# A change to a kernel

A Trainium2 kernel in raw Bass. Each change is traced through the code before it is run; then its result is given, and at the end why.

## The inputs

From the reference program:

~~~python
kernel_name = 'mk_audio_tower_d1_tok_audfeat1024_r4_a3ce44'
~~~

The reference program's inputs, by name, type and shape:

~~~text
x: float32 [64, 2, 4096]
L0_tok_W_embed: float32 [32, 2, 7]
L0_tok_b_embed: float32 [32]
L0_tok_W_proj: float32 [128, 512, 1]
L0_tok_b_proj: float32 [128]
L0_attn_W_in: float32 [256, 1024]
L0_attn_conv_w: float32 [512, 1, 4]
L0_attn_conv_b: float32 [512]
L0_attn_W_xproj: float32 [512, 33]
L0_attn_w_dt: float32 [512]
L0_attn_b_dt: float32 [512]
L0_attn_A_log: float32 [512, 16]
L0_attn_D_param: float32 [512]
L0_attn_W_out: float32 [512, 256]
L0_ffn_w_gate: float32 [256, 8]
L0_ffn_wi: float32 [8, 256, 512]
L0_ffn_wg: float32 [8, 256, 512]
L0_ffn_wo: float32 [8, 512, 256]
~~~

## The kernel

This version passes the check below. Parts that the changes do not touch are left out, as marked.

~~~python
from contextlib import ExitStack
import concourse.bass as bass
from concourse import mybir
ALU = mybir.AluOpType
ACT = mybir.ActivationFunctionType
AX_X = mybir.AxisListType.X
F32 = mybir.dt.float32
BF16 = mybir.dt.bfloat16
I32 = mybir.dt.int32
U32 = mybir.dt.uint32
P = 128
def audio_tower(nc, x, W_embed, b_embed, W_proj, b_proj, W_in, conv_w, conv_b, W_xproj, w_dt, b_dt, A_log,
                D_param, W_out, w_gate, wi, wg, wo, out):
    B, CI, L = x.shape
    CM, _, KW = W_embed.shape
    PAD = KW // 2
    T = W_proj.shape[0]
    DS = W_proj.shape[1] // CM
    C = L // DS
# ... lines 20 to 23 left out
    NK = C // P
    S = A_log.shape[1]
# ... lines 26 to 30 left out
    GB = 4
    GT = GB * T
# ... lines 33 to 35 left out
    EPS = 1e-5
    ROW = C + 2
    TOKENS = B * T
    REG = TOKENS + P
    NT = (2 * TOKENS - E) // P + E
    assert NT % 4 == 3
    MW = 2 * NK * H + NH * C
# ... lines 43 to 47 left out
    assert T == P and GT == 512 and C == 256 and NCH == 4 and G % 2 == 0 and S == 16 and H == 512
    rows_dram = nc.dram_tensor("expert_rows", [E * REG + P, ROW], F32).ap()
    ssm_dram = nc.dram_tensor("ssm_rows", [G, R, GT], F32).ap()
    h_dram = nc.dram_tensor("h_saved_rows", [G, P, GB * C], F32).ap()
    with ExitStack() as ctx:
        def sb(name, shape, dt=F32):
            return ctx.enter_context(nc.sbuf_tensor(name, shape, dt))
        def sem(name):
            return ctx.enter_context(nc.semaphore(name))
# ... lines 57 to 60 left out
        w_out_sb = sb("w_out_sb", [P, NCH, C])
        w_x = sb("w_x", [P, NCH, R])
        w_gate_sb = sb("w_gate_sb", [P, NK, E])
        diag_d = sb("diag_d", [P, NCH, P])
        diag_cw = sb("diag_cw", [P, NCH, TAPS, P])
        w_eff = sb("w_eff", [KX, T])
        a_neg = sb("a_neg", [P, NCH, S])
        cw = sb("cw", [P, NCH, TAPS])
        cb = sb("cb", [P, NCH])
        wdt = sb("wdt", [P, NCH])
        bdt = sb("bdt", [P, NCH])
        dpar = sb("dpar", [P, NCH])
# ... lines 73 to 79 stand in the diff
        SCN = NCH * GT
        arena = sb("arena", [P, E * MW])
        xc = [arena[:, i * SCN:(i + 1) * SCN].rearrange("p (c t) -> p c t", c=NCH) for i in range(2)]
        B_AT, C_AT, X_AT = 2 * SCN, 2 * SCN + S * GT, 2 * SCN + 2 * S * GT
        b_rep = arena[:, B_AT:B_AT + S * GT].rearrange("p (n t) -> p n t", n=S)
        c_rep = arena[:, C_AT:C_AT + S * GT].rearrange("p (n t) -> p n t", n=S)
        dBx = [arena[:, X_AT + i * SCN:X_AT + (i + 1) * SCN].rearrange("p (n t) -> p n t", n=QN) for i in range(2)]
        assert X_AT + 2 * SCN == E * MW
        w_moe = arena[:, :].rearrange("p (e m) -> p e m", e=E)
        delta = sb("delta", [P, NCH, GT])
        soft = sb("soft", [P, NCH, GT])
        u = sb("u", [P, NCH, GT])
        z = sb("z", [P, NCH, GT])
        yz = sb("yz", [P, NCH, GT])
        hc = [sb(f"hc{i}", [P, 2, GT]) for i in range(2)]
        XI = T + TAPS - 1
        xi = [sb(f"xi{i}", [P, GB, XI]) for i in range(2)]
        draw = sb("draw", [P, GT])
        ssm_sb = sb("ssm_sb", [R, GT])
        hnew = sb("hnew", [P, GB, C])
        hres = sb("hres", [P, GB, C])
        xw = sb("xw", [P, GB, NK, KX])
        xn = sb("xn", [P, GB, C])
        xnt = sb("xnt", [P, NK, GT])
        h2 = sb("h2", [P, GB, C])
        xt = [hres[0:KX, 2 * m:2 * m + 2, :].rearrange("p b c -> p (b c)") for m in range(2)]
        row = sb("row", [P, GB, ROW])
        xn2t = xn[:, :, :].rearrange("p (k b) c -> p k (b c)", k=NK)
        stat = sb("stat", [P, GB, 6])
        mv = sb("mv", [P, GB, 2])
        total = sb("total", [P, 2, GB])
        squares = sb("squares", [P, 2, GB])
        veps = sb("veps", [P, 2, GB])
        rstd = sb("rstd", [P, 2, GB])
        negm = sb("negm", [P, 2, GB])
# ... lines 115 to 117 left out
        einv = sb("einv", [P, GB])
# ... lines 119 to 122 left out
        slot = sb("slot", [P, 2, GB], U32)
        row2 = soft[:, :, :].rearrange("p c t -> p (c t)")[:, 0:GB * ROW].rearrange("p (b c) -> p b c", b=GB)
# ... lines 125 to 131 left out
        jlim = sb("jlim", [1, TOKENS // P])
        tile_no = sb("tile_no", [1, NT])
        cmp1 = z[0:1, 0, 0:E * (TOKENS // P)].rearrange("p (e j) -> p e j", e=E)
# ... lines 135 to 140 left out
        tab = sb("tab", [1, 2, NT + 4], I32)
        pad_at = sb("pad_at", [1, E], I32)
        pad_row = sb("pad_row", [P, ROW])
        XB = 4
        xg = [flat(delta[:, :, :])[:, i * ROW:(i + 1) * ROW] for i in range(XB)]
        xgt = [xnt[:, i, 0:C] for i in range(2)]
# ... lines 147 to 150 left out
        tok_id = [sb(f"tok_id{i}", [P, 1], U32) for i in range(XB)]
# ... lines 152 to 176 left out
        py = [psum[:, 4, 0:C], psum[:, 5, 0:C]]
# ... lines 178 to 183 left out
        s_const = sem("s_const")
        s_ctmp = sem("s_ctmp")
        s_zero = sem("s_zero")
        s_set = sem("s_set")
        s_diag = sem("s_diag")
        s_aexp = sem("s_aexp")
        s_wpt = sem("s_wpt")
        s_wptc = sem("s_wptc")
        s_weff = sem("s_weff")
        s_weffc = sem("s_weffc")
        x_loaded = sem("x_loaded")
        tx_full = sem("tx_full")
        tx_free = sem("tx_free")
        emb_full = sem("emb_full")
        emb_free = sem("emb_free")
        h_saved = sem("h_saved")
# ... lines 200 to 212 stand in the diff
        xnt_full = sem("xnt_full")
        xnt_free = sem("xnt_free")
        xi_full = sem("xi_full")
        xi_done = sem("xi_done")
        conv_full = sem("conv_full")
        conv_done = sem("conv_done")
        xc_ready = sem("xc_ready")
        xc_first = sem("xc_first")
        z_full = sem("z_full")
        z_free = sem("z_free")
# ... lines 223 to 250 left out
        row_ready = sem("row_ready")
        t_full = sem("t_full")
        xn2t_ready = sem("xn2t_ready")
        l_full = sem("l_full")
        lsub_ready = sem("lsub_ready")
        lexp_ready = sem("lexp_ready")
        second_exp = sem("second_exp")
        mask_ready = sem("mask_ready")
        n_full = sem("n_full")
        slot_ready = sem("slot_ready")
        scattered = sem("scattered")
        second_set = sem("second_set")
# ... lines 263 to 269 stand in the diff
        tab_ready = sem("tab_ready")
        pad_ready = sem("pad_ready")
        tile_loaded = [sem(f"tile_loaded{i}") for i in range(XB)]
        xg_turned = sem("xg_turned")
        xgt_ready = sem("xgt_ready")
        meta_ready = sem("meta_ready")
        gate_full = sem("gate_full")
        up_full = sem("up_full")
        silu_ready = sem("silu_ready")
        act_ready = sem("act_ready")
# ... lines 280 to 294 left out
        def steps(step, tail):
            for g in range(G):
                step(g, g % 2, g == 0, g < 2, g < G - 2, g == G - 1)
            tail(G - 1)
        def load_windows(eng, g, batches):
            for b in batches:
                def win(first_row, rows_, cut, width):
                    at0 = first_row * DS - PAD + cut
# ... lines 303 to 314 left out
        def _(sp):
# ... lines 316 to 344 left out
            def spread(dst, g, first, count):
                src = ssm_dram[bass.ds(g, 1), first:first + count, :]
                return sp.dma_start(dst, bass.AP(tensor=src.tensor, offset=src.offset, ap=[[0, P], [1, count * GT]]))
# ... lines 348 to 370 left out
            sp.wait_ge(s_set, 1)
            sp.dma_start(rows_dram[E * REG:E * REG + P, :], pad_row[:, :]).then_inc(padded, 16)
            def step(g, par, first, second, more, last):
                if not first:
# ... lines 375 to 377 left out
                if not first:
# ... lines 379 to 397 left out
            def tail(g):
# ... lines 399 to 401 left out
                free_for(C_AT + 2 * QN * GT, (hc_ready, NOWN * G - 4), (hc_pool, NPL * G))
# ... lines 403 to 405 left out
            steps(step, tail)
            sp.wait_ge(pad_ready, 1)
            for e in range(E):
                r = sp.value_load(pad_at[0:1, e:e + 1], min_val=0, max_val=E * REG)
                sp.dma_start(rows_dram[bass.ds(r, P), :], pad_row[:, :]).then_inc(padded, 16)
# ... lines 411 to 413 left out
            def load_tile(i, k, first):
                if not first:
# ... lines 416 to 418 left out
                sp.dma_start(xg[k], rows_dram[bass.ds(r, P), :]).then_inc(tile_loaded[k], 16)
# ... lines 420 to 429 left out
        def _(pool):
# ... lines 431 to 433 left out
            pool.affine_select(out=ident[:, :], in_=ident[:, :], compare_op=ALU.not_equal, fill=1.0, base=0,
                               pattern=[[-1, P]], channel_multiplier=1).then_inc(s_const, 1)
            pool.affine_select(out=below[:, :], in_=below[:, :], compare_op=ALU.is_gt, fill=0.0, base=0,
                               pattern=[[1, P]], channel_multiplier=-1).then_inc(s_const, 1)
# ... lines 438 to 442 left out
            pool.dma_start(w_x[:, :, :], W_xproj.rearrange("(c p) r -> p c r", p=P)).then_inc(s_wts, 16)
            pool.dma_start(w_out_sb[:, :, :], W_out.rearrange("(c p) n -> p c n", p=P)).then_inc(s_wts, 16)
            pool.dma_start(w_gate_sb[:, :, :], w_gate.rearrange("(k p) n -> p k n", p=P)).then_inc(s_wts, 16)
            pool.iota(key_w[:, :, :], pattern=[[0, GB], [-1, E]], base=E, channel_multiplier=0,
                      allow_small_or_imprecise_dtypes=True).then_inc(s_const, 1)
            pool.iota(ebase[:, :], pattern=[[REG, E]], base=0, channel_multiplier=0,
                      allow_small_or_imprecise_dtypes=True).then_inc(s_const, 1)
            pool.iota(jlim[:, :], pattern=[[P, TOKENS // P]], base=0, channel_multiplier=0,
                      allow_small_or_imprecise_dtypes=True).then_inc(s_const, 1)
            pool.iota(tile_no[:, :], pattern=[[1, NT]], base=0, channel_multiplier=0,
# ... lines 453 to 460 stand in the diff
                if c == (1 if g == 0 else 0):
                    pool.wait_ge(ln_ready, g + 1)
                pool.wait_ge(relu_ready, NCH * g + c + 1)
                pool.tensor_tensor(delta[:, c, :], delta[:, c, :], soft[:, c, :], ALU.add).then_inc(delta_ready, 1)
            def make_u(g, par, c):
                pool.wait_ge(delta_ready, NCH * g + c + 1)
                ahead(pool, dbx_ready, UN * (g - 1) + NQ * (c + 1))
                if c < 2:
                    ahead(pool, sum_done, HU * (g - 1) + nth_sum[21] + 1)
                pool.tensor_tensor(u[:, c, :], delta[:, c, :], xc[par][:, c, :], ALU.mult).then_inc(u_ready, 1)
            def make_dbx(g, k):
                c, q = k // NQ, k % NQ
                if q == 0:
                    pool.wait_ge(u_ready, NCH * g + c + 1)
                if c == 0:
                    pool.wait_ge(b_loaded[q], 16 * (g + 1))
                ahead(pool, scan_done, HU * g + 2 * k - 2)
                if g == 0 and k == 0:
                    two = u[:, 0, :].rearrange("p (a t) -> p a t", a=1).broadcast_to([P, 2, GT])
                    pool.tensor_tensor(dBx[0][:, 0:2, :], two, b_rep[:, 0:2, :], ALU.mult).then_inc(dbx_first, 1)
                    pool.tensor_tensor(dBx[0][:, 2:4, :], two, b_rep[:, 2:4, :], ALU.mult).then_inc(dbx_ready, 1)
# ... lines 482 to 496 stand in the diff
                pool.tensor_tensor(row[:, :, C + 1:C + 2], einv[:, :].rearrange("p (b a) -> p b a", a=1),
                                   esecond[:, :].rearrange("p (b a) -> p b a", a=1), ALU.mult).then_inc(second_set, 1)
            def times_c(g, k):
                pool.wait_ge(scan_done, HU * g + k + 1)
                j = k % HC
                if k < HC:
                    pool.wait_ge(c_loaded[j // 2], 16 * (g + 1))
                pool.tensor_tensor(ON_POOL[k], ON_POOL[k], flat(c_rep[:, 2 * j:2 * j + 2, :]), ALU.mult).then_inc(hc_pool, 1)
# ... lines 505 to 510 stand in the diff
                        in_=row[:, b, :], in_offset=None).then_inc(scattered, 16)
            def step(g, par, first, second, more, last):
                add_delta(g, 0)
# ... lines 514 to 545 stand in the diff
                pool.wait_ge(slot_ready, g + 1)
                for k, src in ((0, row2), (1, row)):
                    for b in range(GB):
                        pool.indirect_dma_start(
# ... lines 550 to 562 stand in the diff
                pool.wait_ge(y_ready, i + 1)
                if not first:
                    pool.wait_ge(added, 16 * i)
                pool.sem_inc(passed, 1)
                pool.indirect_dma_start(
                    out=out.rearrange("b o l -> (b o) l"),
                    out_offset=bass.IndirectOffsetOnAxis(ap=tok_id[k][:, 0:1], axis=0), in_=yt[k % 2],
                    in_offset=None, bounds_check=TOKENS - 1, oob_is_err=False, compute_op=ALU.add).then_inc(added, 16)
            for k in range(XB):
                add_tile(k, k, k == 0)
# ... lines 573 to 578 left out
        def _(actq):
# ... lines 580 to 585 left out
            actq.activation(wpt.rearrange("p j t -> p (j t)"), bank_a, ACT.Copy).then_inc(s_wptc, 1)
            actq.wait_ge(s_weff, 1)
            actq.activation(w_eff[:, :], bank_b[0:KX, 0:T], ACT.Copy).then_inc(s_weffc, 1)
            def evac_xt(g, m):
# ... lines 590 to 593 left out
                nc.scalar.activation(xt[m], bank_a[0:KX, :], ACT.Copy).then_inc(tx_free, 1)
            def evac_h(g, m):
# ... lines 596 to 599 left out
                for b in (2 * m, 2 * m + 1):
                    last = nc.scalar.activation(hnew[:, b, :], bank_a[:, (b % 2) * C:(b % 2 + 1) * C], ACT.Identity,
                                                accum_out=total[:, 0, b:b + 1])
                last.then_inc(emb_free, 1)
            def centre(g):
                actq.wait_ge(emb_free, 2 * g + 2)
                nc.scalar.activation(negm[:, 0, :], total[:, 0, :], ACT.Copy, scale=-1.0 / C).then_inc(centred, 1)
            def square(g, part):
                if part == 0:
                    actq.wait_ge(centred, g + 1)
                    ahead(actq, xnt_full, NK * g)
                    ahead(actq, sum_done, HU * (g - 2) + nth_sum[26] + 1)
                    ahead(actq, l_full, g - 2)
                for b in (2 * part, 2 * part + 1):
# ... lines 614 to 620 stand in the diff
                    actq.wait_ge(xnt_full, NK * min(g + 3, G))
                    actq.wait_ge(sum_done, HU * g + nth_sum[26] + 1)
                    ahead(actq, l_full, g)
                for b in (2 * part, 2 * part + 1):
                    last = nc.scalar.activation(xn[:, b, :], h2[:, b, :], ACT.Identity, accum_out=total[:, 1, b:b + 1])
                last.then_inc(summed2, 1)
            def square2(g, part):
                pair = slice(2 * part, 2 * part + 2)
                actq.wait_ge(summed2, 2 * g + part + 1)
                nc.scalar.activation(negm[:, 1, pair], total[:, 1, pair], ACT.Copy, scale=-1.0 / C).then_inc(centred2, 1)
                actq.wait_ge(centred2, 2 * g + part + 1)
                for b in (2 * part, 2 * part + 1):
# ... lines 633 to 658 stand in the diff
                    ahead(actq, xnt_full, NK * g)
                    ahead(actq, sum_done, HU * (g - 2) + nth_sum[26] + 1)
                    ahead(actq, l_full, g - 2)
                for b in (2 * part, 2 * part + 1):
                    last = nc.scalar.activation(xn[:, b, :], hnew[:, b, :], ACT.Identity, scale=rstd[:, 0, b:b + 1],
                                                bias=shift[:, 0, b:b + 1])
                if part == 1:
                    last.then_inc(xn_ready, 1)
            def evac_xnt(g, k):
                actq.wait_ge(xnt_full, NK * g + k + 1)
                nc.scalar.activation(xnt[:, k, :], bank_a, ACT.Copy).then_inc(xnt_free, 1)
            def evac_xi(g, c, bank=bank_a):
                actq.wait_ge(xi_full, NCH * g + c + 1)
                ahead(actq, conv_full, NCH * g + c - 1)
                nc.scalar.activation(xi[c % 2][:, :, TAPS - 1:XI], bank.rearrange("p (b t) -> p b t", b=GB), ACT.Copy)\
                    .then_inc(xi_done, 1)
            def evac_conv(g, par, c, bank=bank_a):
# ... lines 676 to 679 left out
                nc.scalar.activation(xc[par][:, c, :], bank, ACT.Identity, bias=cb[:, c:c + 1]).then_inc(conv_done, 1)
            def conv_silu_first(c, bank):
                actq.wait_ge(conv_full, c + 1)
                done = xc_ready if c >= NCH - 2 else xc_first
                nc.scalar.activation(xc[0][:, c, :], bank, ACT.Silu, bias=cb[:, c:c + 1]).then_inc(conv_done, 1)
                actq.wait_ge(conv_done, c + 1)
                actq.sem_inc(done, 1)
                if c == NCH - 1:
                    load_exp_and_ln()
            def evac_ssm_first():
                actq.wait_ge(ssm_full, 1)
                nc.scalar.activation(ssm_sb[:, :], ssm_bank[0:R, :], ACT.Copy).then_inc(ssm_done, 1)
            def softplus_first():
                actq.wait_ge(draw_loaded, 16)
                nc.scalar.activation(soft[:, 0, :], draw[:, :], ACT.Abs, scale=wdt[:, 0:1], bias=bdt[:, 0:1])\
                    .then_inc(abs_first, 1)
                actq.wait_ge(abs_first, 1)
                nc.scalar.activation(soft[:, 0, :], soft[:, 0, :], ACT.Exp, scale=-1.0).then_inc(sexp_first, 1)
                actq.wait_ge(sexp_first, 1)
                nc.scalar.activation(soft[:, 0, :], soft[:, 0, :], ACT.Ln, bias=1.0).then_inc(ln_first, 1)
                softplus_relu(0, 0)
                evac_z(0, 0)
                for c in range(1, NCH):
                    nc.scalar.activation(soft[:, c, :], draw[:, :], ACT.Abs, scale=wdt[:, c:c + 1],
                                         bias=bdt[:, c:c + 1]).then_inc(abs_ready, 1)
            def softplus_exp_rest():
                actq.wait_ge(abs_ready, NCH - 1)
                nc.scalar.activation(soft[:, 1:, :], soft[:, 1:, :], ACT.Exp, scale=-1.0).then_inc(sexp_ready, 1)
            def softplus_ln_rest():
                actq.wait_ge(sexp_ready, 1)
                nc.scalar.activation(soft[:, 1:, :], soft[:, 1:, :], ACT.Ln, bias=1.0).then_inc(ln_ready, 1)
            def silu_x(g, par):
# ... lines 712 to 714 left out
                nc.scalar.activation(xc[par][:, NCH - 1, :], bank_a, ACT.Silu, bias=cb[:, NCH - 1:NCH])\
                    .then_inc(xc_ready, 1)
                load_exp_and_ln()
            def evac_ssm(g):
                actq.wait_ge(ssm_full, g + 1)
                ahead(actq, ssm_stored, 16 * g)
                nc.scalar.activation(ssm_sb[:, :], bank_a[0:R, :], ACT.Copy).then_inc(ssm_done, 1)
            def softplus_abs(g, c):
# ... lines 723 to 725 left out
                nc.scalar.activation(soft[:, c, :], draw[:, :], ACT.Abs, scale=wdt[:, c:c + 1], bias=bdt[:, c:c + 1])\
                    .then_inc(abs_ready, 1)
            def softplus_exp(g):
                actq.wait_ge(abs_ready, NCH * (g + 1) - 1)
                nc.scalar.activation(soft[:, :, :], soft[:, :, :], ACT.Exp, scale=-1.0).then_inc(sexp_ready, 1)
            def softplus_ln(g):
                actq.wait_ge(sexp_ready, g + 1)
                nc.scalar.activation(soft[:, :, :], soft[:, :, :], ACT.Ln, bias=1.0).then_inc(ln_ready, 1)
            def softplus_relu(g, c):
                ahead(actq, u_ready, NCH * (g - 1) + c + 1)
                ahead(actq, dA_ready, HU * (g - 1) + HC * (c + 1))
                nc.scalar.activation(delta[:, c, :], draw[:, :], ACT.Relu, scale=wdt[:, c:c + 1], bias=bdt[:, c:c + 1])\
                    .then_inc(relu_ready, 1)
            def evac_z(g, c):
                actq.wait_ge(z_full, NCH * g + c + 1)
                ahead(actq, gate_done, NCH * (g - 1) + c + 1)
                nc.scalar.activation(z[:, c, :], bank_a, ACT.Copy).then_inc(z_free, 1)
# ... lines 743 to 745 left out
            def exps(g, k):
# ... lines 747 to 756 left out
                nc.scalar.activation(dst.rearrange("p i (b t) -> p (i b) t", b=GB)[:, :, 0:1],
                                     zeros[:, :].rearrange("p (b a) -> p b a", a=1), ACT.Copy)
                for i in range(2):
# ... lines 760 to 762 left out
                    last = nc.scalar.activation(o, d, ACT.Exp, scale=a_neg[:, c, n:n + 1])
                last.then_inc(dA_ready, 1)
            def norm2(g, part):
                if part == 0:
                    actq.wait_ge(pow2, g + 1)
                    ahead(actq, scattered, 16 * 2 * GB * g)
                for b in (2 * part, 2 * part + 1):
                    last = nc.scalar.activation(row[:, b, 0:C], h2[:, b, :], ACT.Identity, scale=rstd[:, 1, b:b + 1],
                                                bias=shift[:, 1, b:b + 1])
                if part == 1:
                    last.then_inc(row_ready, 1)
            def evac_xn2t(g, k):
# ... lines 775 to 780 stand in the diff
                for b in range(GB):
                    last = nc.scalar.activation(row2[:, b, 0:C], h2[:, b, :], ACT.Identity, scale=rstd[:, 1, b:b + 1],
                                                bias=shift[:, 1, b:b + 1])
                last.then_inc(row_ready, 1)
            def copy_rows(g):
                actq.wait_ge(row_ready, g + 1)
                actq.wait_ge(scattered, 16 * 2 * GB * g)
                nc.scalar.activation(row[:, :, 0:C], row2[:, :, 0:C], ACT.Copy).then_inc(row_copied, 1)
            def router_exp(g):
                actq.wait_ge(lsub_ready, g + 1)
                nc.scalar.activation(r_ex, r_sub, ACT.Exp).then_inc(lexp_ready, 1)
            def second_gate(g):
# ... lines 793 to 798 stand in the diff
                for m in range(2):
                    evac_h(0, m)
# ... lines 801 to 810 stand in the diff
                    evac_xnt(0, k)
                evac_xi(0, 0, emb_pair[0])
                for c in range(NCH):
                    if c + 1 < NCH:
                        evac_xi(0, c + 1, emb_pair[(c + 1) % 2])
                    conv_silu_first(c, emb_pair[c % 2])
                evac_ssm_first()
                for m in range(2):
                    evac_xt(1, m)
                for m in range(2):
# ... lines 821 to 825 left out
            def step(g, par, first, second, more, last):
                for k in range(HU):
# ... lines 828 to 831 left out
                    if first and k == 3:
                        softplus_ln_rest()
                    if first and k in (3, 4, 5):
                        softplus_relu(0, k - 2)
                    if first and k == 0:
                        evac_z(0, 2)
                    if k == 1 and not first:
                        evac_z(g, 2)
                    if k == 2:
                        evac_z(g, 3)
# ... lines 842 to 848 stand in the diff
                        if k in (5, 6):
                            evac_xnt(g + 1, k - 5)
                        if k in (7, 14, 17):
                            evac_xi(g + 1, (7, 10, 14, 17).index(k))
                        if k in (10, 13, 16):
                            evac_conv(g + 1, 1 - par, (10, 13, 16).index(k), bank_a if k == 10 else bank_b)
                    if k == 10:
                        silu_z(g)
                        if not last:
                            evac_xi(g + 1, 1)
                        load_exp_and_ln()
                    if not first:
                        if k == 4:
                            softplus_relu(g, 2)
                            softplus_relu(g, 3)
                        if k in (6, 8):
                            sum2(g - 1, (k - 6) // 2)
# ... lines 866 to 872 stand in the diff
                            evac_xn2t(g - 1, (k - 20) // 2)
                        if k == 25:
                            router_exp(g - 1)
                        if k == 30:
                            second_gate(g - 1)
                    if not last:
                        if k == 19:
                            silu_x(g + 1, 1 - par)
                        if k == 21:
                            evac_ssm(g + 1)
# ... lines 883 to 887 left out
                    if not last:
                        if k in (24, 25, 27):
                            softplus_abs(g + 1, {24: 0, 25: 2, 27: 3}[k])
                        if k == 24:
                            softplus_abs(g + 1, 1)
                        if k == 27:
                            softplus_exp(g + 1)
                        if k == 28:
                            softplus_ln(g + 1)
                        if k == 29:
                            softplus_relu(g + 1, 0)
# ... lines 899 to 911 stand in the diff
                router_exp(g)
                copy_rows(g)
                second_gate(g)
            actq.wait_ge(s_zero, 2)
            front()
            actq.wait_ge(s_diag, N_DIAG + 1)
            exps(0, 0)
            softplus_exp_rest()
            evac_z(0, 1)
            steps(step, tail)
            def evac_x(i, k):
# ... lines 923 to 925 left out
                nc.scalar.activation(xgt[k % 2], px[:, 0:C], ACT.Copy).then_inc(xgt_ready, 1)
# ... lines 927 to 931 left out
            def weigh(i, k):
# ... lines 933 to 936 left out
                nc.scalar.activation(yt[k % 2], py[k % 2], ACT.Copy, scale=tok_w[k][:, 0:1]).then_inc(y_ready, 1)
            def tiles(i, first, last):
                number = 3 if last else XB
                for k in range(number):
# ... lines 941 to 943 left out
                    if not (first and k == 0):
# ... lines 945 to 952 left out
        def _(dve):
            dve.memset(band, 0.0).then_inc(s_band0, 1)
            dve.memset(e_last, 0.0).then_inc(s_band0, 1)
            dve.wait_ge(s_band0, 2)
            dve.memset(e_last[:, KX - 1:KX], 1.0)
            dve.memset(xw[:, :, :, :], 0.0).then_inc(s_band0, 1)
            dve.wait_ge(s_band0, 3)
            dve.memset(xw[:, :, :, KX - 1:KX], 1.0).then_inc(s_zero, 1)
            for i in range(2):
                dve.memset(xi[i][:, :, 0:TAPS - 1], 0.0)
            dve.memset(zeros[:, :], 0.0)
# ... lines 964 to 970 stand in the diff
                    last = nc.vector.bn_stats(stat[:, b, :], h2[:, b, :])
                last.then_inc(last_stats, 1)
                dve.wait_ge(last_stats, 1)
# ... lines 974 to 981 stand in the diff
                    dve.wait_ge(dbx_first, 1)
                elif k % 2 == 0 or (g == 0 and k == 1):
                    dve.wait_ge(dbx_ready, UN * g + k // 2 + 1)
                h = flat(dA[k % 2])
                src = flat(dBx[(k // 2) % 2][:, 2 * (k % 2):2 * (k % 2) + 2, :])
                if k in ON_POOL:
                    state_free(g, k)
                    out_ = ON_POOL[k]
                else:
                    out_ = h
                nc.vector.tensor_tensor_scan(out_, h, src, 0.0, ALU.mult, ALU.add).then_inc(scan_done, 1)
            def state_free(g, k):
# ... lines 994 to 1005 left out
                if k == 23:
                    ahead(dve, row_ready, g)
# ... lines 1008 to 1011 left out
            def times_c(g, k):
# ... lines 1013 to 1022 left out
                nc.vector.tensor_tensor(flat(hc[n % 2][:, :, :]), flat(dA[k % 2]), flat(c_rep[:, 2 * j:2 * j + 2, :]),
                                        ALU.mult).then_inc(hc_ready, 1)
            def gate_y(g, c):
# ... lines 1026 to 1029 left out
                nc.vector.tensor_tensor(yz[:, c, :], yacc[c % 2], z[:, c, :], ALU.mult).then_inc(gate_done, 1)
            def residual(g, m, bank=bank_b):
                dve.wait_ge(o_full, 2 * g + m + 1)
                if m == 0:
                    dve.wait_ge(hres_loaded, 16 * (g + 1))
                    ahead(dve, h2_stored, 16 * g)
                    ahead(dve, row_ready, g)
                dst = h2[:, 2 * m:2 * m + 2, :].rearrange("p b c -> p (b c)")
                src = hres[:, 2 * m:2 * m + 2, :].rearrange("p b c -> p (b c)")
                nc.vector.tensor_tensor(dst, bank, src, ALU.add).then_inc(h2_ready, 1)
# ... lines 1040 to 1051 left out
            def first_keys(g):
                dve.wait_ge(lexp_ready, g + 1)
                nc.vector.scalar_tensor_tensor(out=r_key, in0=r_sub, scalar=0.0, in1=key_w[:, :, :],
                                               op0=ALU.is_ge, op1=ALU.mult).then_inc(dv, 1)
# ... lines 1056 to 1058 left out
            def one_hot(g, n, k, done):
                after(g, n)
                nc.vector.tensor_tensor(oh[:, k, :, :], r_key, bc(kmax[:, :]), ALU.is_equal).then_inc(done, 1)
            def without_first(g):
                after(g, 4)
                nc.vector.scalar_tensor_tensor(out=r_rest, in0=oh[:, 0, :, :], scalar=-1.0e30, in1=r_sub,
                                               op0=ALU.mult, op1=ALU.add).then_inc(dv, 1)
            def exp_sum(g):
                nc.vector.tensor_reduce(esum[:, :], r_ex, AX_X, ALU.add).then_inc(dv, 1)
# ... lines 1068 to 1071 left out
            def exp_inverse(g):
                after(g, 6)
                ahead(dve, second_set, g)
                nc.vector.reciprocal(einv[:, :], esum[:, :]).then_inc(dv, 1)
# ... lines 1076 to 1078 left out
            def second_keys(g):
                after(g, 9)
                nc.vector.tensor_tensor(r_key, r_eq, key_w[:, :, :], ALU.mult).then_inc(dv, 1)
            def positions(g):
# ... lines 1083 to 1085 left out
                nc.vector.tensor_tensor(r_pos, earlier, cb_, ALU.add).then_inc(dv, 1)
            def new_counts(g):
                after(g, 12)
                nc.vector.tensor_tensor(counts[:, :], bank_b[:, GB * E:(GB + 1) * E], counts[:, :], ALU.add)\
                    .then_inc(dv, 1)
            def chosen_positions(g):
                after(g, 13)
                both = bank_b[:, 7 * GB * E:8 * GB * E].rearrange("p (k n) -> p k n", k=1).broadcast_to([P, 2, GB * E])
                nc.vector.tensor_tensor(r_at.rearrange("p k b e -> p k (b e)"), both,
                                        oh[:, :, :, :].rearrange("p k b e -> p k (b e)"), ALU.mult).then_inc(dv, 1)
            def slots(g):
                after(g, 14)
                nc.vector.tensor_reduce(r_slot, r_at, AX_X, ALU.add).then_inc(dv, 1)
            def slots_out(g):
                after(g, 15)
                nc.vector.tensor_copy(slot[:, :, :], r_slot).then_inc(slot_ready, 1)
            def front():
                dve.wait_ge(s_const, 9)
                dve.tensor_copy(counts[:, :], ebase[:, :]).then_inc(s_diag, 1)
                dve.wait_ge(s_par, 16 * N_PAR)
                for c in range(NCH):
                    for k in range(TAPS):
                        dve.tensor_scalar(diag_cw[:, c, k, :], ident[:, :], cw[:, c, k:k + 1], None, ALU.mult)\
                            .then_inc(s_diag, 1)
                dve.wait_ge(s_aexp, 1)
                dve.tensor_scalar(a_neg[:, :, :], a_neg[:, :, :], -1.0, None, ALU.mult)
                for c in range(NCH):
                    dve.tensor_scalar(diag_d[:, c, :], ident[:, :], dpar[:, c:c + 1], None, ALU.mult).then_inc(s_diag, 1)
                dve.wait_ge(s_diag, N_DIAG + 1)
            def step(g, par, first, second, more, last):
                for k in range(HU):
                    scan(g, k)
                    if k == 1 and not first:
# ... lines 1119 to 1126 left out
                    if not first:
# ... lines 1128 to 1145 left out
                    if not first:
# ... lines 1147 to 1193 left out
            steps(step, tail)
            base = ROUTER * G
            dve.wait_ge(slot_ready, G)
# ... lines 1197 to 1199 left out
            J = TOKENS // P
# ... lines 1201 to 1204 left out
            nc.vector.tensor_reduce(nt[:, :], cmp1, AX_X, ALU.add).then_inc(dv, 1)
            dve.wait_ge(dv, base + 3)
            nc.vector.tensor_tensor_scan(tend[:, :], ones_e[:, :], nt[:, :], 0.0, ALU.mult, ALU.add).then_inc(dv, 1)
# ... lines 1208 to 1213 left out
            nc.vector.tensor_reduce(e_of, cmp2, AX_X, ALU.add).then_inc(dv, 1)
            nc.vector.tensor_tensor(cmp3, cmp2, nt_b, ALU.mult).then_inc(dv, 1)
            dve.wait_ge(dv, base + 7)
            nc.vector.tensor_reduce(t_of, cmp3, AX_X, ALU.add).then_inc(dv, 1)
            dve.wait_ge(dv, base + 8)
            nc.vector.tensor_tensor(r_of, tile_no[:, :], t_of, ALU.subtract).then_inc(dv, 1)
            nc.vector.tensor_scalar(b_of, e_of, float(REG), None, ALU.mult).then_inc(dv, 1)
            dve.wait_ge(dv, base + 10)
            nc.vector.scalar_tensor_tensor(out=r_of, in0=r_of, scalar=float(P), in1=b_of,
                                           op0=ALU.mult, op1=ALU.add).then_inc(dv, 1)
            dve.wait_ge(dv, base + 11)
            nc.vector.tensor_scalar(tab[:, 1, 0:NT], r_of, float(E * REG), None, ALU.min).then_inc(dv, 1)
            nc.vector.tensor_scalar(tab[:, 0, 0:NT], e_of, float(E - 1), None, ALU.min).then_inc(dv, 1)
            dve.wait_ge(dv, base + 13)
            dve.sem_inc(tab_ready, 1)
            def meta(i, k):
# ... lines 1230 to 1236 stand in the diff
                dve.wait_ge(up_full, i + 1)
                if not (isinstance(i, int) and i < 2):
                    dve.wait_ge(at_full, i - 1)
                nc.vector.tensor_tensor(act[k % 2], pu[k % 2], sg[k % 2], ALU.mult).then_inc(act_ready, 1)
            def evac_at(i, k):
                dve.wait_ge(at_full, i + 1)
                if not (isinstance(i, int) and i < 2):
                    dve.wait_ge(y_full, i - 1)
                nc.vector.tensor_copy(actt[k % 2], pt).then_inc(actt_ready, 1)
            def tiles(i, first, last):
                number = 3 if last else XB
                for k in range(number):
                    if not (first and k == 0):
# ... lines 1250 to 1258 left out
        def _(pe):
            pe.wait_ge(s_emb, 16 * N_EMB)
            pe.wait_ge(s_const, 1)
# ... lines 1262 to 1366 left out
            def project_out(g, m, b):
                if m == 0 and b == 0:
                    pe.wait_ge(gate_done, NCH * (g + 1))
                    ahead(pe, slot_ready, g)
# ... lines 1371 to 1373 left out
                for c in range(NCH):
                    last = nc.tensor.matmul(bank_b[:, b * C:(b + 1) * C], yz[:, c, t0:t0 + T], w_out_sb[:, c, :],
# ... lines 1376 to 1378 left out
            def project_out_last(g, m, chunks):
# ... lines 1380 to 1385 left out
                for b in range(2):
                    t0 = (2 * m + b) * T
                    for c in chunks:
                        last = nc.tensor.matmul(bank[:, b * C:(b + 1) * C], yz[:, c, t0:t0 + T], w_out_sb[:, c, :],
# ... lines 1390 to 1392 left out
            def turn_row(g, k, src=row):
                if k == 0:
                    pe.wait_ge(row_ready, g + 1)
# ... lines 1396 to 1445 left out
            def step(g, par, first, second, more, last):
                for k in range(HU):
                    if k in (0, 1) and not (first and k == 0):
                        project_z(g, 2 + k, 0)
                    if k in (2, 3, 5, 6) and not first:
# ... lines 1451 to 1464 left out
                    if not first:
# ... lines 1466 to 1484 left out
            def tail(g):
                for m in range(2):
                    project_out_last(g, m, (NCH - 1,))
                pe.wait_ge(slot_ready, g)
                turn_row(g, 0, row2)
                turn_row(g, 1, row2)
# ... lines 1491 to 1494 left out
            steps(step, tail)
            pe.wait_ge(tab_ready, 1)
            pe.wait_ge(w_loaded, 16 * 3 * E)
            def turn_tile(i, k):
# ... lines 1499 to 1501 left out
                for q in range(NK):
                    last = nc.tensor.transpose(px[:, q * P:(q + 1) * P], xg[k][:, q * P:(q + 1) * P], ident[:, :])
                last.then_inc(xg_turned, 1)
            def hidden(i, k, e, base, dst, done):
# ... lines 1506 to 1509 left out
                last.then_inc(done, 1)
# ... lines 1511 to 1517 left out
            def down(i, k, e):
# ... lines 1519 to 1521 left out
                for q in range(NH):
                    w = w_moe[:, bass.ds(e, 1), 2 * NK * H + q * C:2 * NK * H + (q + 1) * C]\
# ... lines 1524 to 1529 left out
            def tiles(i, first, last):
                number = 3 if last else XB
                e = None
                for k in range(number):
                    t = i + k
                    e_before = expert(t - 1) if k == 0 and not first else e if k else None
# ... lines 1536 to 1542 left out
                    if not (first and k == 0):
                        turn_act(t - 1, (k - 1) % XB)
                    hidden(t, k, e, NK * H, pu, up_full)
                    if not (first and k == 0):
# ... lines 1547 to 1574 left out
~~~

## The check

Each version is built for the chip and then run in the instruction-level simulator with its race detector on. The run must end, and the outputs must be finite and agree with the reference within bounds. A version can fail by a data race, a semaphore race, a deadlock, NaN or inf, wrong values, a read of memory that it has not written, or a refusal by the build. The simulator fills memory that was never written with NaN and refuses most reads of bytes that still belong to an earlier tile. The race detector takes semaphore waits and drains, with what follows from them, as order. Queue order serves between TensorE's matmuls and transposes, except in the row-tile case below; on another engine it does not order a compute instruction's write after an earlier compute instruction's read, whatever the distance. It also counts as data races, when nothing orders them, two engines on one PSUM bank and 32-partition quadrant, reads included; two matmuls from different row tiles of one tiling mode into one bank and quadrant; and two Pool instructions in which different Q7 cores both read or both write the same 16 partitions, the cores being counted from each operand's start partition. A wait on an engine's compute instruction covers its earlier compute instructions. Most reads of SBUF or PSUM bytes last written under another tensor's name are refused, padding included.

## Change 1, to the kernel above

~~~diff
--- before.py
+++ after.py
@@ -73,7 +73,7 @@
         below = sb("below", [P, P], BF16)
         ones_bf = sb("ones_bf", [P, P], BF16)
         key_w = sb("key_w", [P, GB, E])
-        eps = sb("eps", [P, 1])
+        half = sb("half", [P, GB])
         zeros = sb("zeros", [P, 2 * GB])
         counts = sb("counts", [P, E])
         tokf = sb("tokf", [P, GB])
@@ -200,13 +200,13 @@
         hres_loaded = sem("hres_loaded")
         last_stats = sem("last_stats")
         last_means = sem("last_means")
-        last_ready = sem("last_ready")
         centred = sem("centred")
         summed2 = sem("summed2")
         centred2 = sem("centred2")
         stat1 = sem("stat1")
         stat2 = sem("stat2")
-        pow_step = [sem(f"pow_step{i}") for i in range(2)]
+        squared = [sem(f"squared{i}") for i in range(2)]
+        root_ready = [sem(f"root_ready{i}") for i in range(2)]
         pow1 = sem("pow1")
         pow2 = sem("pow2")
         xn_ready = sem("xn_ready")
@@ -263,7 +263,6 @@
         row_copied = sem("row_copied")
         last_set = sem("last_set")
         first_set = sem("first_set")
-        tok_step = sem("tok_step")
         dv = sem("dv")
         padded = sem("padded")
         w_loaded = sem("w_loaded")
@@ -453,8 +452,11 @@
                       allow_small_or_imprecise_dtypes=True).then_inc(s_const, 1)
             pool.iota(tokf[:, :], pattern=[[P, GB]], base=0, channel_multiplier=1,
                       allow_small_or_imprecise_dtypes=True).then_inc(s_const, 1)
-            pool.memset(eps[:, :], EPS).then_inc(s_const, 1)
+            pool.memset(half[:, :], -0.5).then_inc(s_const, 1)
             pool.memset(ones_bf[:, :], 1.0).then_inc(s_const, 1)
+            def inverse_root(g, which, ready):
+                pool.wait_ge(ready, g + 1)
+                pool.tensor_tensor(rstd[:, which, :], veps[:, which, :], half[:, :], ALU.pow).then_inc(root_ready[which], 1)
             def add_delta(g, c):
                 if g == 0 and c == 0:
                     pool.wait_ge(ln_first, 1)
@@ -482,15 +484,6 @@
                     return
                 rep = u[:, c, :].rearrange("p (a t) -> p a t", a=1).broadcast_to([P, QN, GT])
                 pool.tensor_tensor(dBx[k % 2], rep, b_rep[:, q * QN:(q + 1) * QN, :], ALU.mult).then_inc(dbx_ready, 1)
-            def first_row(g):
-                pool.wait_ge(slot_ready, g + 1)
-                pool.wait_ge(row_ready, g + 1)
-                pool.tensor_copy(row[:, :, C:C + 1].bitcast(I32), tokf[:, :].rearrange("p (b a) -> p b a", a=1))\
-                    .then_inc(tok_step, 1)
-                pool.tensor_copy(row[:, :, C + 1:C + 2], einv[:, :].rearrange("p (b a) -> p b a", a=1))\
-                    .then_inc(first_set, 1)
-                pool.wait_ge(tok_step, g + 1)
-                pool.tensor_scalar(tokf[:, :], tokf[:, :], float(GT), 1.0, ALU.add, ALU.mult)
             def second_row(g):
                 pool.wait_ge(scattered, 16 * (2 * GB * g + GB))
                 pool.wait_ge(second_exp, g + 1)
@@ -505,6 +498,7 @@
             def scatter(g, k, b0):
                 if b0 == 0:
                     pool.wait_ge((first_set, second_set)[k], g + 1)
+                    pool.wait_ge(slot_ready, g + 1)
                 for b in (b0, b0 + 1):
                     pool.indirect_dma_start(
                         out=rows_dram[:, :], out_offset=bass.IndirectOffsetOnAxis(ap=slot[:, k, b:b + 1], axis=0),
@@ -514,32 +508,34 @@
                 make_u(g, par, 0)
                 for k in range(UN):
                     make_dbx(g, k)
+                    if k == 1 and not last:
+                        inverse_root(g + 1, 0, stat1)
                     if k in (3 if first else 0, 6, 11):
                         c = {0: 1, 3: 1, 6: 2, 11: 3}[k]
                         add_delta(g, c)
                         make_u(g, par, c)
                     if not second:
-                        if k == 2:
-                            first_row(g - 2)
                         if k in (2, 3):
                             scatter(g - 2, 0, 2 * (k - 2))
                         if k == 4:
                             second_row(g - 2)
                         if k in (4, 5):
                             scatter(g - 2, 1, 2 * (k - 4))
+                    if k == 7 and not first:
+                        inverse_root(g - 1, 1, stat2)
                     if k in (8, 9, 10, 12, 13, 14):
                         times_c(g, {8: 12, 9: 15, 10: 18, 12: 21, 13: 23, 14: 26}[k])
             def scatter_last(g):
                 pool.wait_ge(row_ready, g + 1)
                 pool.wait_ge(mask_ready, g + 1)
                 weight = einv[:, :].rearrange("p (b a) -> p b a", a=1)
-                pool.tensor_copy(row2[:, :, C:C + 1].bitcast(I32), tokf[:, :].rearrange("p (b a) -> p b a", a=1))\
-                    .then_inc(last_set, 1)
+                pool.tensor_scalar(row2[:, :, C:C + 1], tokf[:, :].rearrange("p (b a) -> p b a", a=1), float(g * GT), 1.0,
+                                   ALU.add, ALU.mult).then_inc(last_set, 1)
                 pool.tensor_copy(row2[:, :, C + 1:C + 2], weight).then_inc(last_set, 1)
                 pool.wait_ge(row_copied, 1)
                 pool.wait_ge(second_exp, g + 1)
-                pool.tensor_copy(row[:, :, C:C + 1].bitcast(I32), tokf[:, :].rearrange("p (b a) -> p b a", a=1))\
-                    .then_inc(last_set, 1)
+                pool.tensor_scalar(row[:, :, C:C + 1], tokf[:, :].rearrange("p (b a) -> p b a", a=1), float(g * GT), 1.0,
+                                   ALU.add, ALU.mult).then_inc(last_set, 1)
                 pool.tensor_tensor(row[:, :, C + 1:C + 2], weight, esecond[:, :].rearrange("p (b a) -> p b a", a=1),
                                    ALU.mult).then_inc(last_set, 1)
                 pool.wait_ge(last_set, 4)
@@ -550,13 +546,15 @@
                             out=rows_dram[:, :], out_offset=bass.IndirectOffsetOnAxis(ap=slot[:, k, b:b + 1], axis=0),
                             in_=src[:, b, :], in_offset=None).then_inc(scattered, 16)
             def tail(g):
-                first_row(g - 1)
                 scatter(g - 1, 0, 0)
                 scatter(g - 1, 0, 2)
+                inverse_root(g, 1, stat2)
                 second_row(g - 1)
                 scatter(g - 1, 1, 0)
                 scatter(g - 1, 1, 2)
                 scatter_last(g)
+            pool.wait_ge(s_const, 9)
+            inverse_root(0, 0, stat1)
             steps(step, tail)
             pool.wait_ge(h2_stored, 16 * G)
             def add_tile(i, k, first):
@@ -614,7 +612,12 @@
                     last = nc.scalar.activation(xn[:, b, :], hnew[:, b, :], ACT.Square, bias=negm[:, 0, b:b + 1],
                                                 accum_out=squares[:, 0, b:b + 1])
                 if part == 1:
-                    last.then_inc(stat1, 1)
+                    last.then_inc(squared[0], 1)
+                    variance(g, 0, stat1)
+            def variance(g, which, ready):
+                actq.wait_ge(squared[which], g + 1)
+                nc.scalar.activation(veps[:, which, :], squares[:, which, :], ACT.Copy, scale=1.0 / C, bias=EPS)\
+                    .then_inc(ready, 1)
             def sum2(g, part):
                 actq.wait_ge(h2_ready, 2 * g + part + 1)
                 if part == 0:
@@ -633,26 +636,14 @@
                     last = nc.scalar.activation(xn[:, b, :], h2[:, b, :], ACT.Square, bias=negm[:, 1, b:b + 1],
                                                 accum_out=squares[:, 1, b:b + 1])
                 if part == 1:
-                    last.then_inc(stat2, 1)
-            def root(g, which, spread_of, scale, done):
-                step = pow_step[which]
-                nc.scalar.activation(veps[:, which, :], spread_of, ACT.Ln, scale=scale, bias=eps[:, 0:1]).then_inc(step, 1)
-                actq.wait_ge(step, 2 * g + 1)
-                nc.scalar.activation(rstd[:, which, :], veps[:, which, :], ACT.Exp, scale=-0.5).then_inc(step, 1)
-                actq.wait_ge(step, 2 * g + 2)
+                    last.then_inc(squared[1], 1)
+                    variance(g, 1, stat2)
+            def shifts(g, which, done):
+                actq.wait_ge(root_ready[which], g + 1)
                 for b in range(GB):
                     last = nc.scalar.activation(shift[:, which, b:b + 1], negm[:, which, b:b + 1], ACT.Copy,
                                                 scale=rstd[:, which, b:b + 1])
                 last.then_inc(done, 1)
-            def root1(g):
-                actq.wait_ge(stat1, g + 1)
-                root(g, 0, squares[:, 0, :], 1.0 / C, pow1)
-            def root2(g):
-                actq.wait_ge(stat2, g + 1)
-                root(g, 1, squares[:, 1, :], 1.0 / C, pow2)
-            def root2_last(g):
-                actq.wait_ge(last_ready, 1)
-                root(g, 1, mv[:, :, 1], 1.0, pow2)
             def norm1(g, part):
                 if part == 0:
                     actq.wait_ge(pow1, g + 1)
@@ -775,6 +766,11 @@
                 actq.wait_ge(t_full, NK * g + k + 1)
                 actq.wait_ge(sum_done, HU * g + nth_sum[26] + 1)
                 nc.scalar.activation(xn2t[:, k, :], bank_b, ACT.Copy).then_inc(xn2t_ready, 1)
+            def shifts_last(g):
+                actq.wait_ge(last_means, 1)
+                nc.scalar.activation(veps[:, 1, :], mv[:, :, 1], ACT.Copy, bias=EPS).then_inc(stat2, 1)
+                nc.scalar.activation(negm[:, 1, :], mv[:, :, 0], ACT.Copy, scale=-1.0)
+                shifts(g, 1, pow2)
             def norm2_last(g):
                 actq.wait_ge(pow2, g + 1)
                 actq.wait_ge(delta_ready, NCH * (g + 1))
@@ -793,6 +789,12 @@
                 actq.wait_ge(dv, ROUTER * g + 7)
                 ahead(actq, second_set, g)
                 nc.scalar.activation(esecond[:, :], second[:, :], ACT.Exp).then_inc(second_exp, 1)
+            def first_row(g):
+                actq.wait_ge(row_ready, g + 1)
+                nc.scalar.activation(row[:, :, C:C + 1], tokf[:, :].rearrange("p (b a) -> p b a", a=1), ACT.Copy,
+                                     bias=float(g * GT))
+                nc.scalar.activation(row[:, :, C + 1:C + 2], einv[:, :].rearrange("p (b a) -> p b a", a=1), ACT.Copy)\
+                    .then_inc(first_set, 1)
             def front():
                 for m in range(2):
                     evac_xt(0, m)
@@ -801,10 +803,9 @@
                 centre(0)
                 square(0, 0)
                 square(0, 1)
-                actq.wait_ge(s_const, 9)
-                root1(0)
                 actq.wait_ge(s_par, 16 * N_PAR)
                 actq.activation(a_neg[:, :, :], a_neg[:, :, :], ACT.Exp).then_inc(s_aexp, 1)
+                shifts(0, 0, pow1)
                 norm1(0, 0)
                 norm1(0, 1)
                 for k in range(NK):
@@ -842,7 +843,7 @@
                     if not last and not first and k == 0:
                         square(g + 1, 1)
                     if not last and k == 1:
-                        root1(g + 1)
+                        shifts(g + 1, 0, pow1)
                     if not last and k in (2, 3):
                         norm1(g + 1, k - 2)
                     if not last:
@@ -866,7 +867,7 @@
                         if k in (7, 9):
                             square2(g - 1, (k - 7) // 2)
                         if k == 13:
-                            root2(g - 1)
+                            shifts(g - 1, 1, pow2)
                         if k in (14, 16):
                             norm2(g - 1, (k - 14) // 2)
                         if k in (20, 22):
@@ -899,13 +900,15 @@
                             softplus_relu(g + 1, 1)
                         if k in (30, 31):
                             evac_z(g + 1, k - 30)
+                    if not first and k == 31:
+                        first_row(g - 1)
                     if more:
                         if k == 29:
                             centre(g + 2)
                         if k == 30:
                             square(g + 2, 0)
             def tail(g):
-                root2_last(g)
+                shifts_last(g)
                 norm2_last(g)
                 evac_xn2t(g, 0)
                 evac_xn2t(g, 1)
@@ -964,7 +967,7 @@
             dve.memset(ones_e[:, :], 1.0).then_inc(s_zero, 1)
             dve.memset(pad_row[:, :], 0.0).then_inc(s_band0, 1)
             dve.wait_ge(s_band0, 4)
-            dve.memset(pad_row[:, C:C + 1].bitcast(I32), TOKENS).then_inc(s_set, 1)
+            dve.memset(pad_row[:, C:C + 1], float(TOKENS)).then_inc(s_set, 1)
             def stats_last(g):
                 dve.wait_ge(h2_ready, 2 * g + 2)
                 for b in range(GB):
@@ -974,8 +977,6 @@
                 for b in range(GB):
                     last = nc.vector.bn_aggr(mv[:, b, :], stat[:, b, :])
                 last.then_inc(last_means, 1)
-                dve.wait_ge(last_means, 1)
-                nc.vector.tensor_scalar(negm[:, 1, :], mv[:, :, 0], -1.0, None, ALU.mult).then_inc(last_ready, 1)
             def scan(g, k):
                 dve.wait_ge(dA_ready, HU * g + k + 1)
                 if g == 0 and k == 0:
@@ -1230,7 +1231,7 @@
                 dve.wait_ge(tile_loaded[k], (16 * (i // XB + 1)) if isinstance(i, int) else (i - k) * (16 // XB) + 16)
                 if not (isinstance(i, int) and i < XB):
                     dve.wait_ge(added, 16 * (i - XB + 1))
-                nc.vector.tensor_copy(tok_id[k][:, :], xg[k][:, C:C + 1].bitcast(U32))
+                nc.vector.tensor_copy(tok_id[k][:, :], xg[k][:, C:C + 1])
                 nc.vector.tensor_copy(tok_w[k][:, :], xg[k][:, C + 1:C + 2]).then_inc(meta_ready, 1)
             def gated(i, k):
                 dve.wait_ge(silu_ready, i + 1)
~~~

### Trace

1. The hunks, in order.
 - `eps` [P,1] becomes `half` [P,GB].
 - Semaphores `last_ready`, `pow_step` and `tok_step` go; `squared[2]` and `root_ready[2]` come.
 - Pool fills `half` with -0.5 under the same `s_const` increment and gains `inverse_root`, which writes `rstd`.
 - Pool's `first_row` goes; `scatter` gains a `slot_ready` wait; `inverse_root` calls are placed at k==1, k==7, in the tail and before `steps`.
 - `scatter_last` writes the token number as fp32 from a constant `tokf`.
 - ACT gains `variance`, `shifts`, `shifts_last` and `first_row`; the `root*` functions go; the front loses its `s_const` wait.
 - DVE stores the pad token as a float, drops the `negm[:,1]` write of `stats_last`, and `meta` converts fp32 to U32.

2. Constants. Printed `s_const` increments: two selects, `key_w`, `ebase`, `jlim`, `tile_no`, `tokf`, `half`, `ones_bf`, which is 9. Pool waits for 9 before `inverse_root(0, 0, stat1)`, so `half` is landed. Does ACT still see `tokf`? ACT's `shifts(0, 0, pow1)` waits `root_ready[0] >= 1`, raised by Pool after its wait for 9. That closes it.

3. Norm 1. `variance(g,0)` waits `squared[0] >= g+1`, writes `veps[:,0]` and raises `stat1`; Pool waits `g+1`, writes `rstd[:,0]` and raises `root_ready[0]`; `shifts` waits for that. Can `rstd[:,0]` be overwritten while `norm1(g)` reads it? `inverse_root(g+1)` follows `stat1 = g+2`, raised by an ACT instruction after `norm1(g)`, and a wait covers earlier instructions. `veps[:,0]` is rewritten only after ACT has waited `root_ready[0]`. `negm[:,0]` comes from `centre`, which `square` awaited through `centred`. Ordered.

4. Stalls. Pool at k==1 of step g waits `stat1 >= g+2`, which ACT raises at k==0 of step g. For g=0 it must come from the front's unprinted lines, since k==0 excludes `first`. Before the wait Pool has issued products 0 and 1, enough for scans 0 to 3. ACT then waits at k==1 for a result Pool can give.
 At k==7, `make_dbx` has waited `scan_done >= 32g+12` (HU being 32), hence scan 11 and its exponentials, so ACT is past `square2(g-1, 1)` at k==9. ACT's wait at k==13 is met from there. In the tail, `scatter(g-1, 0, 0)` needs `first_set = G-1`; `first_row(g-1)` runs at k==31 for steps 1 to G-1, giving G-1. `stat2` receives G-1 from `variance` and one from `shifts_last`, making G. No cycle shows.

5. Token numbers. `tokf` holds p + 128b; bias `g*GT` replaces the running addition. Row, pad and `meta` all now use fp32 values, and `tensor_copy` converts them to U32. The values are small integers, exact in fp32. The wrong-value suspicion closes.

6. ACT's `first_row(g)` waits only `row_ready >= g+1`. Who orders its read of `einv`? The old Pool version waited `slot_ready`. `exp_inverse` is DVE work after `after(g, 6)`. Working back from `second_keys` after 9, `new_counts` after 12 and `slots_out` after 15, the likely numbering has the sum as 6, the second maximum as 7 and `einv` as 8. `second_gate` at k==30 waits `dv >= ROUTER*g+7`, which would stop one short. The exponential waits at k near 31 could cover `einv` through a later scan, but DVE's placement of `exp_inverse` and those waits are left out. The question stays open. The reverse hazard on `einv` closes: `exp_inverse` of the next group waits `second_set`, after Pool waited `first_set`.

7. `row` itself: `norm2(g,0)` waits all scatters of the previous group, and `first_row` follows it on ACT. `second_row` waits the first scatters of its own group. `first_set` sits on the second of the two writes, so it covers both. Closed.

8. `shifts_last`, the last group. The lines are `activation(veps[:, 1, :], mv[:, :, 1], ACT.Copy, bias=EPS).then_inc(stat2, 1)`, then `activation(negm[:, 1, :], mv[:, :, 0], ACT.Copy, scale=-1.0)` with no increment, then `shifts(g, 1, pow2)`. What orders the read of `negm[:, 1, b:b+1]` in `shifts` after that write? The only wait between is `root_ready[1] >= G`. It is raised by Pool, which waited `stat2 >= G`, which was raised by the `veps` instruction. That covers `veps` and everything before it; the `negm` write is issued after it. No completion of the `negm` write feeds any wait before the read. The old code put this write on DVE and closed it with `last_ready`.

9. Does ACT's queue order suffice? The check takes waits and drains as order and, between compute instructions of one engine, grants queue order only to TensorE's matmuls and transposes, except in the row-tile case. The Trainium skill's VectorE page reports that a same-engine read just after a write, with no semaphore, returns stale data, and it names a ScalarE accumulator output used as the next operation's `scale` too. The four shift instructions directly follow the `negm` write in ACT's queue, with only a sequencer wait between. The earlier code on this engine awaits such pairs: `centred2` stands between the `negm[:,1]` write and its use in `square2`. The read in `shifts` is therefore unordered on every schedule.

10. The overwrite side there is fine: earlier `negm[:,1]` readers precede `pow2`, awaited in `norm2`. Legality of `ALU.pow` on Pool: the Trainium skill does not say; the operands are SBUF fp32 with equal start partitions, and no PSUM is touched.

11. Forecast. The uncovered `negm[:, 1, :]` write followed by its read in `shifts` should be reported as a race whatever the timing; the `einv` read may be a second one, met earlier, of the same kind. A refusal of `pow` is the lesser doubt. A data race is the expected first failure.

Verdict before the run: it fails with a data race (chance of passing: 10 in 100).

### Result

The version failed with a data race.

~~~text
RaceCondition: Single-core race (core 0)
READ(negm) without proper synchronization with prior op WRITE(negm) which is Activation instruction #2677, but this READ is only synchronized with Activation instructions through #2676.
Prior Instruction I-7600 : ACT Activation out=[dt.float32@negm_set+4:[[8, 128], [1, 4]]] in=[dt.float32@mv_set:[[8, 128], [2, 4]], 0, -1, 0] func=ActivationFunctionType.Copy 
Current Instruction I-7602 : ACT Activation wait:S[root_ready1]>=16 out=[dt.float32@shift_set+4:[[8, 128], [1, 1]]] in=[dt.float32@negm_set+4:[[8, 128], [1, 1]], 0, dt.float32@rstd_set+4:[[8, 128], [1, 1]], 0] func=ActivationFunctionType.Copy 
~~~

## Trying a fix

Steps 8 and 9 found this fault: `negm` is written by Activation #2677, one past #2676, the `veps` write that `root_ready1` >= 16 covers. Putting the `negm` write ahead of the `stat2` increment lets the existing chain cover both.

~~~diff
--- before.py
+++ after.py
@@ -769,6 +769,6 @@
             def shifts_last(g):
                 actq.wait_ge(last_means, 1)
+                nc.scalar.activation(negm[:, 1, :], mv[:, :, 0], ACT.Copy, scale=-1.0)
                 nc.scalar.activation(veps[:, 1, :], mv[:, :, 1], ACT.Copy, bias=EPS).then_inc(stat2, 1)
-                nc.scalar.activation(negm[:, 1, :], mv[:, :, 0], ACT.Copy, scale=-1.0)
                 shifts(g, 1, pow2)
             def norm2_last(g):
~~~

`stat2` now completes after both writes, Pool's `inverse_root` waits for it, and `root_ready[1]` carries that order back to `shifts`. No count changes, and `last_means` still precedes both reads of `mv`. Earlier users of `negm[:, 1, :]` are covered by `pow2`. The open `einv` read of `first_row` ran in earlier steps without a report. What remains is a fault hidden later, in the last scatters or the token conversion. Chance of passing: 84 in 100.

The patched version passed the check.

The run confirms that the order of the two writes was the fault, and the check reports no second one behind it; the patched version was not run on a chip. The patch cures the fault with no new wait or semaphore. It gives up one small overlap: Pool's last `inverse_root` can no longer start before the `negm` write completes. A semaphore on that write, awaited before `shifts`, looks equally sufficient, though no run tested it.

## Why change 1 failed

The deciding rule is the check's: waits and drains give order, and a wait on an engine's compute instruction covers it and that engine's earlier compute instructions, never a later one. Queue order does not serve between two ACT compute instructions.

Before the change DVE wrote `negm[:, 1, :]` for the last group and raised `last_ready`, which `root2_last` awaited.

For a chip the matter is unclear. The Trainium skill's VectorE page reports stale same-engine reads without a semaphore, but here the read waits for a Pool round trip that starts from the `veps` write, issued before the `negm` write. No run here settles that case.

The trace in hindsight. Step 8 decided the case and holds, and step 9 supplied the rule about ACT's queue.

Step 6 guessed at the numbering of the `dv` increments and left the `einv` read open. The patched version has the same `first_row` and the same wait on `row_ready`, so the check accepts that read, likely through lines left out. The `ALU.pow` doubt of step 10 is settled for the check: the failing version built and ran up to the race, and the patched version keeps that line. Part of step 4 rested on unprinted front lines.

To carry over. When a write moves onto the engine that reads it, check that a drain stands between the two, or that the semaphore the reader waits for traces back to that write or to a later compute instruction of that engine. An increment on the instruction just before it does not cover it.
